# A change to a kernel

A Trainium2 kernel in raw Bass. Each change is traced through the code before it is run; then its result is given, and at the end why.

## The inputs

From the reference program:

~~~python
kernel_name = 'mk_decoder_postln_d1_seqx_r8_6a2b5c'
~~~

The reference program's inputs, by name, type and shape:

~~~text
x: float32 [32, 64, 128]
ctx_512: float32 [32, 64, 64]
itok_BxS2xS_0_7: int32 [32, 64, 64]
L0_attn_log_dt: float32 [128]
L0_attn_A_real: float32 [128, 32]
L0_attn_A_imag: float32 [128, 32]
L0_attn_C_real: float32 [128, 32]
L0_attn_C_imag: float32 [128, 32]
L0_attn_D: float32 []
L0_xattn_proj_in: float32 [8, 256, 128]
L0_xattn_proj_out: float32 [8, 128, 256]
L0_ffn_W1: float32 [128, 512]
L0_ffn_b1: float32 [512]
L0_ffn_quantum_phases: float32 [512]
L0_ffn_quantum_weights_real: float32 [512]
L0_ffn_quantum_weights_imag: float32 [512]
L0_ffn_W2: float32 [512, 128]
L0_ffn_b2: float32 [128]
~~~

## The kernel

This version passes the check below. Parts that the changes do not touch are left out, as marked.

~~~python
from contextlib import ExitStack
import concourse.bass as bass
from concourse import mybir
F32 = mybir.dt.float32
F32R = mybir.dt.float32r
I32 = mybir.dt.int32
ALU = mybir.AluOpType
ACT = mybir.ActivationFunctionType
AX_X = mybir.AxisListType.X
P = 128
TWO_PI_HI = 6.28125
TWO_PI_LO = 0.0019353071795864769
INV_TWO_PI = 0.15915494309189535
ROUND = 12582912.0
PI_BELOW = 3.1415925
TWO_PI_BELOW = 6.283185
EPS = 1e-5
def view(ap, dims, shift=0):
    return bass.AP(ap.tensor, ap.offset + shift, [list(ap.ap[0])] + [list(d) for d in dims])
SLOTS = {
    "y_turn": -16, "z1": -15, "stats1": -14, "var1": -13, "rstd1": -12, "norm1a": -11, "norm1b": -10,
    "xt_turn": -9, "xt_high": -8, "xt_low": -7,
# ... lines 23 to 28 left out
PER_BLOCK = {"f_first", "f_turn", "f_hid", "f_frac", "f_sine", "f_mix", "f_high", "f_low", "f_second"}
F_STEP = (4, 4, 3, 1)
def s4d_moe_ffn_decoder(nc, x, x_rev, gate_w, gate_id, s4d_par, w_in, w_out, w1, w2, ffn_par,
                        kpad, gates, y_dram, out):
    T = x.shape[1]
    L = gate_w.shape[0] // 2
    H = x.shape[0]
    N = (s4d_par.shape[1] - 2) // 4
    B = T // L
    E, F = gates.shape[0], w1.shape[1]
    NB = w_in.shape[1] // P
    DH = NB // E
    GT = 512
    G = T // GT
    TG = GT // P
    BG = GT // L
    FB = F // P
    LAG = 4
    RING = 5
    JC = 4
    HH = H // 2 // JC
    HQ = H // 4
    assert H == P and L == 64 and B == 32 and FB == 4 and NB == 16 and G == 4 and N == 32 and E == 8
    with ExitStack() as ctx:
        def sb(name, shape, dt=F32):
            return ctx.enter_context(nc.sbuf_tensor(name, shape, dt))
        def sem(name):
            return ctx.enter_context(nc.semaphore(name))
        GS = E * GT
        NGB = 3
# ... lines 59 to 61 left out
        win_raw, wout_raw = gate_g[1][:, 0:NB * P], gate_g[1][:, NB * P:2 * NB * P]
        ids = gate_g[2][:, 0:1024].bitcast(I32)
        gws = gate_g[2][:, 1024:2048]
        mask = [gate_g[2][:, 2048 + 1024 * i:3072 + 1024 * i] for i in range(2)]
        tbuf = sb("tbuf", [P, H // 2 * L])
        toep = tbuf[:, :].rearrange("p (h l) -> p h l", l=L)
        hid = [tbuf[:, 512 * i:512 * i + 512] for i in range(FB)]
        turn = [tbuf[:, 2048 + 512 * i:2560 + 512 * i] for i in range(FB)]
        xs = sb("xs", [P, T])
        scr = sb("scr", [P, 7168])
        xrev = scr[:, 0:2048]
        gsum = scr[:, 2048:4096]
        y_gelu = scr[:, 4096:6144]
        w1_raw = scr[:, 6144:6656]
        w2_raw = scr[:, 6656:7168]
        gated = [scr[:, 512 * i:512 * i + 512] for i in range(RING)]
        whole = [scr[:, 2560 + 512 * i:3072 + 512 * i] for i in range(2)]
        o_sb = scr[:, 6144:6656]
        y_sb = scr[:, 6656:7168]
        fin = scr[:, 5120:5632]
        y_t = [scr[:, 4096 + 512 * i:4608 + 512 * i] for i in range(2)]
        xt_h, xt_l = sb("xt_h", [P, T], F32R), sb("xt_l", [P, T], F32R)
        win_h, win_l = sb("win_h", [P, NB * P], F32R), sb("win_l", [P, NB * P], F32R)
        wout_h, wout_l = sb("wout_h", [P, NB * P], F32R), sb("wout_l", [P, NB * P], F32R)
        w1_h, w1_l = sb("w1_h", [P, F], F32R), sb("w1_l", [P, F], F32R)
# ... lines 87 to 89 left out
        AR = 3
        act_h, act_l = sb("act_h", [P, AR, GT], F32R), sb("act_l", [P, AR, GT], F32R)
        ones = sb("ones", [P, P])
        ident = sb("ident", [P, P])
        pairs = sb("pairs", [P, 32])
        nhalf = sb("nhalf", [P, TG])
        warm = sb("warm", [P, 1])
        kp = sb("kp", [P, 2 * L])
        fc = sb("fc", [P, 4 * FB + 1])
        s4 = sb("s4", [P, 4 * N + 2])
        ar, ai, cr, ci = (s4[:, N * i:N * i + N] for i in range(4))
        ldt, dsk = s4[:, 4 * N:4 * N + 1], s4[:, 4 * N + 1:4 * N + 2]
        NA = N + FB
        ang, kturn, rest, sn, sh, cs, tq = (sb(n, [P, NA]) for n in ("ang", "kturn", "rest", "sn", "sh", "cs", "tq"))
        dt_ = sb("dt_", [P, 1])
        ea, dre, mag, zm, are, den, inv, t0, t1, t2, t3, nr, ni = (
            sb(n, [P, N]) for n in ("ea", "dre", "mag", "zm", "are", "den", "inv", "t0", "t1", "t2", "t3", "nr", "ni"))
        qpow = sb("qpow", [P, 8 * 2 * N])
        ppow = sb("ppow", [P, 8 * 2 * N])
        xn2 = [scr[:, 3584:4096], scr[:, 5632:6144], ppow[:, :]]
# ... lines 110 to 112 left out
        tp = sb("tp", [P, 4 * 2 * N])
        tr = sb("tr", [P, 4 * 2 * N])
        cff, tbias = sb("cff", [P, FB]), sb("tbias", [P, FB])
# ... lines 116 to 121 left out
        bank = ctx.enter_context(nc.psum_tensor("bank", [P, 8, 512], F32))
        o_ps, y_ps = bank[:, 0, :], bank[:, 3, :]
        HR = 3
        h_ps = [bank[:, 4 + i, :] for i in range(HR)]
        def f_ps(m):
            return h_ps[m % FB - 2] if m >= FB * G - 2 else bank[:, 1 + m % 2, :]
        t_ps = bank[:, 7, :]
        names = """par ids gws xrev x win wout w1 w2 ffn kpad ystore gstore store
            cst exp dre mag rest sin zm zhi inv den pp pq red kp qpow
            whi wlo mask gsum gev conv gelu yturn z1 var1 rstd1 xn1 xt xth xtl
            in gated hi lo out oev ot z2 var2 rstd2 xn2 x2t x2h x2l
            fin turn whole fev frac sine mix ah ahp al fout yev yt z3 var3 rstd3 res dchain pchain stats1 stats2 stats3"""
        S = {n: sem("s_" + n) for n in names.split()}
        s_toep = [sem(f"s_toep{c}") for c in range(4)]
        s_gate = [[sem(f"s_gate{g}_{i}") for i in range(2)] for g in range(G)]
        s_yload = [sem(f"s_yload{g}") for g in range(G)]
        s_stats = [S["stats1"], S["stats2"], S["stats3"]]
        s_var, s_rstd = [S["var1"], S["var2"], S["var3"]], [S["rstd1"], S["rstd2"], S["rstd3"]]
        def grp(t, g):
            return t[:, g * GT:(g + 1) * GT]
        def slot(stage, g, f=0):
            t = NB * g + SLOTS[stage]
            if stage in PER_BLOCK:
                return t + F_STEP[g] * f
            return t - (F_STEP[0] - F_STEP[g]) * (FB - 1) if SLOTS[stage] >= SLOTS["y_evac"] else t
        def due(stage, t):
            for g in range(G):
                if stage in PER_BLOCK:
                    for f in range(FB):
                        if slot(stage, g, f) == t:
                            return FB * g + f
                elif slot(stage, g) == t and (g > 0 or SLOTS[stage] > 0):
                    return g
            return None
        LAST_SLOT = slot("norm3", G - 1)
        turn_read = {"y_turn": S["z1"], "xt_turn": S["xtl"], "o_turn": S["z2"], "x2_turn": S["x2l"],
                     "out_turn": S["z3"]}
        turns = [(stage, g) for t in range(LAST_SLOT + 1) for stage in turn_read
                 if (g := due(stage, t)) is not None]
        block = ctx.enter_context(nc.Block())
        @block.sync
        def _(sp):
            sp.dma_start(s4[:, :], s4d_par).then_inc(S["par"], 16)
            sp.dma_start(fc[:, :], ffn_par).then_inc(S["ffn"], 16)
            sp.dma_start(ids, gate_id).then_inc(S["ids"], 16)
            sp.dma_start(gws, gate_w).then_inc(S["gws"], 16)
            sp.dma_start(xrev, x_rev).then_inc(S["xrev"], 16)
            sp.dma_start(xs[:, :], x).then_inc(S["x"], 16)
            sp.wait_ge(S["kp"], 1)
            sp.dma_start(kpad, kp[:, :]).then_inc(S["kpad"], 16)
            sp.wait_ge(S["kpad"], 16)
            for c in range(2):
                for r in range(2):
                    q = 2 * r + c
                    sp.dma_start(toep[L * r:L * r + L, HQ * c:HQ * c + HQ, :],
                                 bass.AP(kpad.tensor, 1 + q * HQ * 2 * L, [[1, L], [2 * L, HQ], [1, L]])) \
                        .then_inc(s_toep[2 * c + r], 16)
            sp.wait_ge(S["gev"], 2)
            for j in range(4):
                sp.dma_start(bass.AP(gates.tensor, j * T, [[T // 2, 2], [4 * T, 2], [1, T // 2]]),
                             gsum[32 * j:32 * j + 2, :].rearrange("q (a t) -> q a t", a=2)).then_inc(S["gstore"], 16)
            sp.wait_ge(S["gelu"], 2)
            for j in range(JC):
                sp.dma_start(bass.AP(y_dram.tensor, j * 2 * HH * L, [[H * L, B], [1, 2 * HH * L]]),
                             y_gelu[32 * j:32 * j + 32, :]).then_inc(S["ystore"], 16)
            sp.wait_ge(S["gstore"], 64)
            def load_gates(g, i):
                if g >= NGB:
                    sp.wait_ge(S["gated"], NB * (g - NGB + 1))
                half = E // 2
                sp.dma_start(gate_g[g % NGB][:, i * half * GT:(i + 1) * half * GT]
                             .rearrange("p (e t) -> p e t", e=half),
                             bass.AP(gates.tensor, i * half * T + g * GT, [[0, P], [T, half], [1, GT]])) \
                    .then_inc(s_gate[g][i], 16)
            def load_y(g):
                if g >= 2:
                    sp.wait_ge(S["yturn"], g - 1)
                sp.dma_start(y_t[g % 2].rearrange("h (b l) -> h b l", l=L),
                             bass.AP(y_dram.tensor, g * BG * H * L, [[L, H], [H * L, BG], [1, L]])) \
                    .then_inc(s_yload[g], 16)
            sp.wait_ge(S["red"], 1)
            load_gates(0, 0)
            sp.wait_ge(S["ystore"], 64)
            load_y(0)
            load_gates(0, 1)
            load_y(1)
            sp.wait_ge(S["wlo"], 10)
            load_gates(1, 0)
            load_gates(1, 1)
            load_y(2)
            sp.wait_ge(S["gsum"], 16)
            load_gates(2, 0)
            load_gates(2, 1)
            load_y(3)
            load_gates(3, 0)
            load_gates(3, 1)
            for g in range(G):
                sp.wait_ge(S["res"], g + 1)
                sp.dma_start(grp(out, g), fin).then_inc(S["store"], 16)
            sp.wait_ge(S["store"], 16 * G)
        @block.gpsimd
        def _(pool):
            chain = [0]
            def link(ins):
                chain[0] += 1
                ins.then_inc(S["pchain"], 1)
                pool.wait_ge(S["pchain"], chain[0])
            tt = nc.gpsimd.tensor_tensor
            nc.gpsimd.memset(pairs[:, :], 0.0).then_inc(S["cst"], 1)
            nc.gpsimd.memset(nhalf[:, :], -0.5).then_inc(S["cst"], 1)
            link(nc.gpsimd.memset(ones[:, :], 1.0))
            pool.wait_ge(S["cst"], 2)
            nc.gpsimd.affine_select(out=ident[:, :], in_=ones[:, :], compare_op=ALU.is_equal, fill=0.0,
                                    base=0, pattern=[[-1, P]], channel_multiplier=1).then_inc(S["cst"], 1)
            pool.wait_ge(S["cst"], 3)
            for q in range(2):
                nc.gpsimd.memset(pairs[L * q:L * q + L, q:q + 1], 1.0).then_inc(S["cst"], 1)
                pool.wait_ge(S["cst"], 4 + q)
            pool.wait_ge(S["par"], 16)
            pool.wait_ge(S["exp"], 1)
            nc.gpsimd.tensor_scalar(are[:, :], ea[:, :], -1.0, None, ALU.mult)
            tt(t0[:, :], ea[:, :], ea[:, :], ALU.mult)
            link(tt(t1[:, :], ai, ai, ALU.mult))
            link(tt(den[:, :], t0[:, :], t1[:, :], ALU.add))
            nc.gpsimd.tensor_scalar(den[:, :], den[:, :], 0.5, None, ALU.mult).then_inc(S["den"], 1)
            pool.wait_ge(S["zm"], 1)
            zc = qpow[:, 3 * N:4 * N]
            tt(t0[:, :], cr, zm[:, :], ALU.mult)
            tt(t1[:, :], ci, zc, ALU.mult)
            tt(t2[:, :], ci, zm[:, :], ALU.mult)
            link(tt(t3[:, :], cr, zc, ALU.mult))
            tt(nr[:, :], t0[:, :], t1[:, :], ALU.add)
            link(tt(ni[:, :], t2[:, :], t3[:, :], ALU.subtract))
            tt(t0[:, :], nr[:, :], are[:, :], ALU.mult)
            tt(t1[:, :], ni[:, :], ai, ALU.mult)
            tt(t2[:, :], ni[:, :], are[:, :], ALU.mult)
            link(tt(t3[:, :], nr[:, :], ai, ALU.mult))
            tt(nr[:, :], t0[:, :], t1[:, :], ALU.add)
            link(tt(ni[:, :], t2[:, :], t3[:, :], ALU.subtract))
            pool.wait_ge(S["inv"], 1)
            tt(ppow[:, 0:N], nr[:, :], inv[:, :], ALU.mult)
            link(tt(ppow[:, N:2 * N], ni[:, :], inv[:, :], ALU.mult))
            for i, m in enumerate((1, 2, 4)):
                pool.wait_ge(S["zhi"], i + 1)
                src = ppow[:, 0:2 * N * m]
                yr = zhi[:, 2 * N * i:2 * N * i + N]
# ... lines 268 to 283 left out
            def weight_low(dst, raw, high, w, i):
                tt(dst[:, w], raw[:, w], high[:, w].bitcast(F32), ALU.subtract).then_inc(S["wlo"], 1)
            i = 0
            for dst, raw, high, count in ((win_l, win_raw, win_h, 4), (wout_l, wout_raw, wout_h, 4),
                                          (w1_l, w1_raw, w1_h, 1), (w2_l, w2_raw, w2_h, 1)):
                pool.wait_ge(S["whi"], {4: 1 + (dst is wout_l), 1: 3 + (dst is w2_l)}[count])
                for c in range(count):
                    weight_low(dst, raw, high, slice(512 * c, 512 * c + 512), i)
                    i += 1
            def inv_std(k, g):
                pool.wait_ge(s_var[k], g + 1)
                if k != 1:
                    link(tt(rs[k][:, :], ve[k][:, :], nhalf[:, :], ALU.pow))
                    tt(shift[k][:, :], nmean[k][:, :], rs[k][:, :], ALU.mult).then_inc(s_rstd[k], 1)
                else:
                    tt(rs[k][:, :], ve[k][:, :], nhalf[:, :], ALU.pow).then_inc(s_rstd[k], 1)
            def low(n):
                pool.wait_ge(S["hi"], n + 1)
                if n >= RING:
                    pool.wait_ge(S["out"], n - RING + 1)
                tt(hb_l[:, n % RING, :], gated[n % RING], hb_h[:, n % RING, :].bitcast(F32), ALU.subtract) \
                    .then_inc(S["lo"], 1)
            inv_std(0, 0)
            for t in range(LAST_SLOT + 1):
# ... lines 308 to 310 left out
                        inv_std(k, g)
                if t < NB * G:
                    low(t)
                elif (m := due("f_high", t)) is not None:
                    pool.wait_ge(S["mix"], m + 1)
                    pool.wait_ge(S["fout"], m - AR + 1)
                    nc.gpsimd.tensor_scalar(act_h[:, m % AR, :], hid[m % FB], 0.0, None, ALU.max) \
                        .then_inc(S["ahp"], 1)
        @block.scalar
        def _(act):
            av = nc.scalar.activation
            act.dma_start(win_raw, w_in).then_inc(S["win"], 16)
            act.dma_start(wout_raw, w_out).then_inc(S["wout"], 16)
            act.dma_start(w1_raw, w1).then_inc(S["w1"], 16)
            act.dma_start(w2_raw, w2).then_inc(S["w2"], 16)
            act.wait_ge(S["cst"], 5)
            av(warm[:, :], nhalf[:, 0:1], ACT.Exp)
            act.wait_ge(S["par"], 16)
            av(dt_[:, :], ldt, ACT.Exp)
            av(ea[:, :], ar, ACT.Exp).then_inc(S["exp"], 1)
            act.wait_ge(S["dre"], 1)
            av(mag[:, :], dre[:, :], ACT.Exp).then_inc(S["mag"], 1)
            act.wait_ge(S["rest"], 1)
            av(sn[:, :], rest[:, :], ACT.Sin)
            av(sh[:, :], rest[:, :], ACT.Sin, scale=0.5).then_inc(S["sin"], 1)
            for arrived, dst, raw in (("win", win_h, win_raw), ("wout", wout_h, wout_raw), ("w1", w1_h, w1_raw),
                                      ("w2", w2_h, w2_raw)):
                act.wait_ge(S[arrived], 16)
                av(dst[:, :], raw, ACT.Copy).then_inc(S["whi"], 1)
            for a in range(2):
                act.wait_ge(S["gsum"], 8 * (a + 1))
                av(gsum[:, 1024 * a:1024 * a + 1024], bank[:, 4 + 2 * a:6 + 2 * a, :].rearrange("p a b -> p (a b)"),
                   ACT.Copy).then_inc(S["gev"], 1)
            for c in range(2):
                act.wait_ge(S["conv"], c + 1)
                av(view(y_gelu, [[2 * GT, 2], [1, GT]], c * GT), bank[:, 2 * c:2 * c + 2, :], ACT.Gelu) \
                    .then_inc(S["gelu"], 1)
            def normalise(buf, k, g, done, tiles=range(TG)):
                act.wait_ge(s_rstd[k], g + 1)
                for c in tiles:
                    last = av(buf[:, c * P:(c + 1) * P], buf[:, c * P:(c + 1) * P], ACT.Identity,
                              bias=shift[k][:, c:c + 1], scale=rs[k][:, c:c + 1])
                last.then_inc(done, 1)
            def xt_high(g):
                act.wait_ge(S["xt"], g + 1)
                av(grp(xt_h, g), t_ps, ACT.Copy).then_inc(S["xth"], 1)
# ... lines 357 to 359 left out
            def high(n):
                act.wait_ge(S["gated"], n + 1)
                if n >= RING:
                    act.wait_ge(S["out"], n - RING + 1)
                av(hb_h[:, n % RING, :], gated[n % RING], ACT.Copy).then_inc(S["hi"], 1)
            def f_turn(m):
                f = m % FB
                act.wait_ge(S["fin"], m + 1)
                if m >= FB:
                    act.wait_ge(S["al"], m - FB + 1)
                av(turn[f], f_ps(m), ACT.Identity, bias=tbias[:, f:f + 1], scale=0.1 * INV_TWO_PI) \
                    .then_inc(S["turn"], 1)
                act.wait_ge(S["turn"], m + 1)
                if m >= 2:
                    act.wait_ge(S["frac"], m - 1)
                av(whole[m % 2], turn[f], ACT.Copy, bias=ROUND).then_inc(S["whole"], 1)
            def f_hid(m):
                f = m % FB
                av(hid[f], f_ps(m), ACT.Identity, bias=fc[:, 3 * FB + f:3 * FB + f + 1]).then_inc(S["fev"], 1)
            def f_sine(m):
                act.wait_ge(S["frac"], m + 1)
                av(turn[m % FB], turn[m % FB], ACT.Sin, scale=-TWO_PI_BELOW).then_inc(S["sine"], 1)
            def f_high(m):
                act.wait_ge(S["mix"], m + 1)
                if m >= AR:
                    act.wait_ge(S["fout"], m - AR + 1)
                av(act_h[:, m % AR, :], hid[m % FB], ACT.Relu).then_inc(S["ah"], 1)
            for t in range(LAST_SLOT + 1):
# ... lines 388 to 399 left out
                if (g := due("x2_high", t)) is not None:
                    act.wait_ge(S["x2t"], g + 1)
                    if g >= 1:
                        act.wait_ge(S["fin"], FB * g)
                    av(x2_h[:, :], t_ps, ACT.Copy).then_inc(S["x2h"], 1)
                if (m := due("f_high", t)) is not None and t < NB * G:
                    f_high(m)
                if (m := due("f_sine", t)) is not None:
                    f_sine(m)
# ... lines 409 to 412 left out
                if (g := due("y_evac", t)) is not None:
                    act.wait_ge(S["fout"], FB * (g + 1))
                    if g >= 1:
                        act.wait_ge(S["yt"], g)
                    av(y_sb, y_ps, ACT.Identity, bias=fc[:, 4 * FB:4 * FB + 1]).then_inc(S["yev"], 1)
                if (g := due("norm3", t)) is not None:
                    normalise(fin, 2, g, S["res"])
        @block.vector
        def _(dve):
            chain = [0]
            def link(ins):
                chain[0] += 1
                ins.then_inc(S["dchain"], 1)
                dve.wait_ge(S["dchain"], chain[0])
            tt, ts, stt = nc.vector.tensor_tensor, nc.vector.tensor_scalar, nc.vector.scalar_tensor_tensor
            nc.vector.memset(kp[:, 0:L], 0.0)
            nc.vector.memset(qpow[:, 0:N], 1.0)
            link(nc.vector.memset(qpow[:, N:2 * N], 0.0))
            dve.wait_ge(S["par"], 16)
            dve.wait_ge(S["ffn"], 16)
            nc.vector.tensor_copy(ang[:, N:NA], fc[:, 0:FB])
            dve.wait_ge(S["exp"], 1)
            ts(dre[:, :], ea[:, :], dt_[:, 0:1], -1.0, ALU.mult, ALU.mult).then_inc(S["dre"], 1)
            link(ts(ang[:, 0:N], ai, dt_[:, 0:1], None, ALU.mult))
            link(ts(kturn[:, :], ang[:, :], INV_TWO_PI, ROUND, ALU.mult, ALU.add))
# ... lines 438 to 451 left out
            def square(dst, src):
                tt(td[:, 0:2 * N], src, src, ALU.mult)
                link(stt(dst[:, N:2 * N], src[:, 0:N], 2.0, src[:, N:2 * N], ALU.mult, ALU.mult))
                return tt(dst[:, 0:N], td[:, 0:N], td[:, N:2 * N], ALU.subtract)
            def times(dst, src, by, m):
                s3 = [[2 * N, m], [N, 2], [1, N]]
                tt(view(td[:, :], s3), view(src, s3), view(by[:, 0:N], [[0, m], [0, 2], [1, N]]), ALU.mult)
                link(tt(view(te[:, :], s3), view(src, s3), view(by[:, N:2 * N], [[0, m], [0, 2], [1, N]]), ALU.mult))
                s2 = [[2 * N, m], [1, N]]
                tt(view(dst, s2), view(td[:, :], s2), view(te[:, :], s2, N), ALU.subtract)
                return tt(view(dst, s2, N), view(td[:, :], s2, N), view(te[:, :], s2), ALU.add)
            def q_(c, m=1):
                return qpow[:, 2 * N * c:2 * N * (c + m)]
# ... lines 465 to 470 left out
            link(times(q_(3), q_(2), q_(1), 1))
            times(q_(5, 3), q_(1, 3), q_(4), 3).then_inc(S["qpow"], 1)
            dve.wait_ge(S["qpow"], 1)
            tt(tq[:, 0:FB], cs[:, N:NA], fc[:, FB:2 * FB], ALU.mult)
            link(tt(kturn[:, 0:FB], sn[:, N:NA], fc[:, 2 * FB:3 * FB], ALU.mult))
            link(tt(tq[:, 0:FB], tq[:, 0:FB], kturn[:, 0:FB], ALU.add))
            stt(cff[:, :], tq[:, 0:FB], 0.1, fc[:, 2 * FB:3 * FB], ALU.mult, ALU.mult)
            link(ts(tbias[:, :], rest[:, N:NA], INV_TWO_PI, None, ALU.mult))
            link(stt(tbias[:, :], fc[:, 3 * FB:4 * FB], 0.1 * INV_TWO_PI, tbias[:, :], ALU.mult, ALU.add))
            for a, m, need in ((0, 4, 2), (4, 2, 3)):
                dve.wait_ge(S["pp"], need)
                part = prod[:, 16 * N * a:16 * N * (a + m)]
# ... lines 483 to 488 left out
            nc.vector.tensor_reduce(kp[:, L + 48:L + 64], view(prod[:, 6 * 16 * N:8 * 16 * N], [[2 * N, 16], [1, N]]),
                                    AX_X, ALU.add).then_inc(S["red"], 1)
            dve.wait_ge(S["red"], 1)
            ts(kp[:, L:L + 1], kp[:, L:L + 1], dsk, None, ALU.add).then_inc(S["kp"], 1)
            dve.wait_ge(S["ids"], 16)
            dve.wait_ge(S["gws"], 16)
            for e in range(E):
                if e >= 2:
                    dve.wait_ge(S["gsum"], 2 * (e - 1))
                stt(mask[e % 2], ids, float(e), gws, ALU.is_equal, ALU.mult).then_inc(S["mask"], 1)
            def stats(src, k):
                for c in range(TG):
                    last = nc.vector.bn_stats(stat[k][:, c, :], src[:, c * P:(c + 1) * P])
                last.then_inc(s_stats[k], 1)
            def variance(k, g):
                dve.wait_ge(s_stats[k], g + 1)
                for c in range(TG):
                    last = nc.vector.bn_aggr(mv[k][:, c, :], stat[k][:, c, :])
                link(last)
                if k != 1:
                    ts(nmean[k][:, :], view(mv[k][:, 0, :], [[2, TG]]), -1.0, None, ALU.mult)
                ts(ve[k][:, :], view(mv[k][:, 0, :], [[2, TG]], 1), EPS, None, ALU.add).then_inc(s_var[k], 1)
            def normalise(buf, k, g, done):
                dve.wait_ge(s_rstd[k], g + 1)
                for c in range(TG):
                    last = ts(buf[:, c * P:(c + 1) * P], buf[:, c * P:(c + 1) * P], mv[k][:, c, 0:1],
                              rs[k][:, c:c + 1], ALU.subtract, ALU.mult)
                last.then_inc(done, 1)
            def add_gelu(g):
                dve.wait_ge(S["yturn"], g + 1)
                if g == 0:
                    dve.wait_ge(S["x"], 16)
                tt(grp(xs, g), t_ps, grp(xs, g), ALU.add).then_inc(S["z1"], 1)
            def xt_low(g):
                dve.wait_ge(S["xth"], g + 1)
                tt(grp(xt_l, g), t_ps, grp(xt_h, g).bitcast(F32), ALU.subtract).then_inc(S["xtl"], 1)
# ... lines 525 to 529 left out
            def gate_block(n):
                g, j = divmod(n, NB)
                if j % (NB // 2) == 0:
                    dve.wait_ge(s_gate[g][j // (NB // 2)], 16)
                dve.wait_ge(S["in"], n + 1)
                if n >= RING:
                    dve.wait_ge(S["hi"], n - RING + 1)
                    dve.wait_ge(S["lo"], n - RING + 1)
                e = j // DH
                stt(gated[n % RING], h_ps[n % HR], 0.0, gate_g[g % NGB][:, e * GT:(e + 1) * GT],
                    ALU.max, ALU.mult).then_inc(S["gated"], 1)
            def f_frac(m):
                dve.wait_ge(S["whole"], m + 1)
                stt(turn[m % FB], whole[m % 2], ROUND, turn[m % FB], ALU.subtract, ALU.subtract) \
                    .then_inc(S["frac"], 1)
            def f_mix(m):
                f = m % FB
                dve.wait_ge(S["sine"], m + 1)
                stt(hid[f], turn[f], cff[:, f:f + 1], hid[f], ALU.mult, ALU.add).then_inc(S["mix"], 1)
            HB = sum(slot("f_high", g, f) < NB * G for g in range(G) for f in range(FB))
            def f_low(m):
                if slot("f_high", *divmod(m, FB)) < NB * G:
                    dve.wait_ge(S["ah"], m + 1)
                else:
                    dve.wait_ge(S["ahp"], m + 1 - HB)
                if m >= AR:
                    dve.wait_ge(S["fout"], m - AR + 1)
                stt(act_l[:, m % AR, :], hid[m % FB], 0.0, act_h[:, m % AR, :].bitcast(F32),
                    ALU.max, ALU.subtract).then_inc(S["al"], 1)
            for t in range(LAST_SLOT + 1):
                if t < NB * G:
# ... lines 561 to 563 left out
                if (g := due("xt_low", t)) is not None:
                    xt_low(g)
                for k, z, src in ((0, "z1", lambda g: grp(xs, g)), (1, "z2", lambda g: xn2[g % 3]),
                                  (2, "z3", lambda g: fin)):
                    if (g := due(f"stats{k + 1}", t)) is not None:
                        dve.wait_ge(S[z], g + 1)
                        stats(src(g), k)
                    if (g := due(f"var{k + 1}", t)) is not None:
                        variance(k, g)
                if (g := due("z2", t)) is not None:
                    dve.wait_ge(S["ot"], g + 1)
                    tt(xn2[g % 3], t_ps, grp(xs, g), ALU.add).then_inc(S["z2"], 1)
                if (g := due("norm2", t)) is not None:
                    normalise(xn2[g % 3], 1, g, S["xn2"])
                if (g := due("x2_low", t)) is not None:
                    dve.wait_ge(S["x2h"], g + 1)
                    if g >= 1:
                        dve.wait_ge(S["fin"], FB * g)
                    tt(x2_l[:, :], t_ps, x2_h[:, :].bitcast(F32), ALU.subtract).then_inc(S["x2l"], 1)
                if (m := due("f_low", t)) is not None:
                    f_low(m)
# ... lines 585 to 587 left out
                    f_frac(m)
                if (g := due("z3", t)) is not None:
                    dve.wait_ge(S["yt"], g + 1)
                    if g >= 1:
                        dve.wait_ge(S["store"], 16 * g)
                    tt(fin, t_ps, xn2[g % 3], ALU.add).then_inc(S["z3"], 1)
        @block.tensor
        def _(pe):
            mm = nc.tensor.matmul
            pe.wait_ge(S["cst"], 5)
            for e in range(E):
                pe.wait_ge(S["mask"], e + 1)
                for i in range(2):
                    mm(bank[32 * (e % 4):32 * (e % 4) + 32, 4 + 2 * (e // 4) + i, :], pairs[:, :],
                       mask[e % 2][:, i * 512:(i + 1) * 512], start=True, stop=True).then_inc(S["gsum"], 1)
            pe.wait_ge(S["xrev"], 16)
            xr = xrev.rearrange("p (b h) -> p h b", b=B)
            for c in range(2):
                pe.wait_ge(s_toep[2 * c], 16)
                pe.wait_ge(s_toep[2 * c + 1], 16)
                for i in range(HH // 2):
                    for r in range(2):
                        for j in range(JC):
                            last = mm(bank[32 * j:32 * j + 32, 2 * c + r, i * L:(i + 1) * L],
                                      xr[L * r:L * r + L, HH * j + HH // 2 * c + i, :],
                                      toep[L * r:L * r + L, HQ * c + HH // 2 * j + i, :], start=True, stop=True)
                last.then_inc(S["conv"], 1)
            def three(dst, wh, wl, vh, vl, first, last):
                mm(dst, wh, vh, start=first, stop=False)
                mm(dst, wl, vh, start=False, stop=False)
                return mm(dst, wh, vl, start=False, stop=last)
            def turn4(dst, src, done):
                for c in range(TG):
                    last = nc.tensor.transpose(dst[:, c * P:(c + 1) * P], src[:, c * P:(c + 1) * P], ident[:, :])
                last.then_inc(S[done], 1)
            def y_turn(g):
                pe.wait_ge(s_yload[g], 16)
                turn4(t_ps, y_t[g % 2], "yturn")
            def xt_turn(g):
                pe.wait_ge(S["xn1"], 2 * g + 2)
                turn4(t_ps, grp(xs, g), "xt")
# ... lines 629 to 632 left out
            def before_read(stage, g):
                i = turns.index((stage, g))
                before, k = turns[i - 1] if i else ("xt_turn", 0)
                pe.wait_ge(turn_read[before], k + 1)
            def first_product(n):
                g, j = divmod(n, NB)
                if j == 0:
                    pe.wait_ge(S["xtl"], g + 1)
                if n >= HR:
                    pe.wait_ge(S["gated"], n - HR + 1)
                w = slice(j * P, (j + 1) * P)
                three(h_ps[n % HR], win_h[:, w], win_l[:, w], grp(xt_h, g), grp(xt_l, g), True, True) \
                    .then_inc(S["in"], 1)
            def second_product(n):
                g, j = divmod(n, NB)
                if n == 0:
                    pe.wait_ge(S["gelu"], 2)
                if j == 0 and g >= 1:
                    pe.wait_ge(S["oev"], g)
                pe.wait_ge(S["lo"], n + 1)
                w = slice(j * P, (j + 1) * P)
                r = n % RING
                three(o_ps, wout_h[:, w], wout_l[:, w], hb_h[:, r, :], hb_l[:, r, :], j == 0, j == NB - 1) \
                    .then_inc(S["out"], 1)
            def f_first(m):
                f = m % FB
                if f == 0:
                    pe.wait_ge(S["x2l"], m // FB + 1)
                if m >= FB * G - 2:
                    pe.wait_ge(S["gated"], NB * G)
                elif m >= 2:
                    pe.wait_ge(S["fev"], m - 1)
                w = slice(f * P, (f + 1) * P)
                three(f_ps(m), w1_h[:, w], w1_l[:, w], x2_h[:, :], x2_l[:, :], True, True) \
                    .then_inc(S["fin"], 1)
            def f_second(m):
                f = m % FB
                if f == 0 and m >= FB:
                    pe.wait_ge(S["yev"], m // FB)
                pe.wait_ge(S["al"], m + 1)
                w = slice(f * P, (f + 1) * P)
                r = m % AR
                three(y_ps, w2_h[:, w], w2_l[:, w], act_h[:, r, :], act_l[:, r, :], f == 0, f == FB - 1) \
                    .then_inc(S["fout"], 1)
# ... lines 677 to 703 left out
def kernel(**inputs):
# ... lines 705 to 714 left out
    def halves(v):
        return v.reshape(2, b // 2, l, l).transpose(0, 2, 1, 3).reshape(2 * l, t // 2)
    def blocks(v):
        return v.reshape(-1, 128).T
# ... lines 719 to 738 left out
    for name, v in laid.items():
        v = _np.ascontiguousarray(v)
        arrays[f"in_{name}_dram"] = v
        args.append(nc.dram_tensor(f"in_{name}_dram", v.shape, _mybir.dt.from_np(v.dtype), kind="ExternalInput").ap())
    fp32 = _mybir.dt.float32
    args.append(nc.dram_tensor("kpad", (h, 2 * l), fp32, kind="Internal").ap())
    args.append(nc.dram_tensor("gates", (experts, t), fp32, kind="Internal").ap())
    args.append(nc.dram_tensor("y_dram", (b, h, l), fp32, kind="Internal").ap())
    args.append(nc.dram_tensor("out_0_dram", (128, t), fp32, kind="ExternalOutput").ap())
# ... lines 748 to 752 left out
~~~

## The check

Each version is built for the chip and then run in the instruction-level simulator with its race detector on. The run must end, and the outputs must be finite and agree with the reference within bounds. A version can fail by a data race, a semaphore race, a deadlock, NaN or inf, wrong values, a read of memory that it has not written, or a refusal by the build. The simulator fills memory that was never written with NaN and refuses most reads of bytes that still belong to an earlier tile.

## Change 1, to the kernel above

~~~diff
--- before.py
+++ after.py
@@ -64,7 +64,7 @@
         gws = gate_g[2][:, 1024:2048]
         mask = [gate_g[2][:, 2048 + 1024 * i:3072 + 1024 * i] for i in range(2)]
         tbuf = sb("tbuf", [P, H // 2 * L])
-        toep = tbuf[:, :].rearrange("p (h l) -> p h l", l=L)
+        toep = tbuf[:, :].rearrange("p (c v) -> p c v", c=2)
         hid = [tbuf[:, 512 * i:512 * i + 512] for i in range(FB)]
         turn = [tbuf[:, 2048 + 512 * i:2560 + 512 * i] for i in range(FB)]
         xs = sb("xs", [P, T])
@@ -78,8 +78,8 @@
         whole = [scr[:, 2560 + 512 * i:3072 + 512 * i] for i in range(2)]
         o_sb = scr[:, 6144:6656]
         y_sb = scr[:, 6656:7168]
-        fin = scr[:, 5120:5632]
         y_t = [scr[:, 4096 + 512 * i:4608 + 512 * i] for i in range(2)]
+        fin = [scr[:, 5120:5632], y_t[0]]
         xt_h, xt_l = sb("xt_h", [P, T], F32R), sb("xt_l", [P, T], F32R)
         win_h, win_l = sb("win_h", [P, NB * P], F32R), sb("win_l", [P, NB * P], F32R)
         wout_h, wout_l = sb("wout_h", [P, NB * P], F32R), sb("wout_l", [P, NB * P], F32R)
@@ -95,6 +95,7 @@
         nhalf = sb("nhalf", [P, TG])
         warm = sb("warm", [P, 1])
         kp = sb("kp", [P, 2 * L])
+        kt = sb("kt", [L, P])
         fc = sb("fc", [P, 4 * FB + 1])
         s4 = sb("s4", [P, 4 * N + 2])
         ar, ai, cr, ci = (s4[:, N * i:N * i + N] for i in range(4))
@@ -102,8 +103,8 @@
         NA = N + FB
         ang, kturn, rest, sn, sh, cs, tq = (sb(n, [P, NA]) for n in ("ang", "kturn", "rest", "sn", "sh", "cs", "tq"))
         dt_ = sb("dt_", [P, 1])
-        ea, dre, mag, zm, are, den, inv, t0, t1, t2, t3, nr, ni = (
-            sb(n, [P, N]) for n in ("ea", "dre", "mag", "zm", "are", "den", "inv", "t0", "t1", "t2", "t3", "nr", "ni"))
+        ea, dre, mag, zm, are, den, inv, t0, t1, t2, t3 = (
+            sb(n, [P, N]) for n in ("ea", "dre", "mag", "zm", "are", "den", "inv", "t0", "t1", "t2", "t3"))
         qpow = sb("qpow", [P, 8 * 2 * N])
         ppow = sb("ppow", [P, 8 * 2 * N])
         xn2 = [scr[:, 3584:4096], scr[:, 5632:6144], ppow[:, :]]
@@ -126,7 +127,7 @@
         def f_ps(m):
             return h_ps[m % FB - 2] if m >= FB * G - 2 else bank[:, 1 + m % 2, :]
         t_ps = bank[:, 7, :]
-        names = """par ids gws xrev x win wout w1 w2 ffn kpad ystore gstore store
+        names = """nhalf kzero kturn kt par ids gws xrev x win wout w1 w2 ffn kpad ystore gstore
             cst exp dre mag rest sin zm zhi inv den pp pq red kp qpow
             whi wlo mask gsum gev conv gelu yturn z1 var1 rstd1 xn1 xt xth xtl
             in gated hi lo out oev ot z2 var2 rstd2 xn2 x2t x2h x2l
@@ -134,6 +135,7 @@
         S = {n: sem("s_" + n) for n in names.split()}
         s_toep = [sem(f"s_toep{c}") for c in range(4)]
         s_gate = [[sem(f"s_gate{g}_{i}") for i in range(2)] for g in range(G)]
+        s_store = [sem(f"s_store{i}") for i in range(2)]
         s_yload = [sem(f"s_yload{g}") for g in range(G)]
         s_stats = [S["stats1"], S["stats2"], S["stats3"]]
         s_var, s_rstd = [S["var1"], S["var2"], S["var3"]], [S["rstd1"], S["rstd2"], S["rstd3"]]
@@ -154,6 +156,8 @@
                     return g
             return None
         LAST_SLOT = slot("norm3", G - 1)
+        TB = 2 * FB + 1
+        TE = G * FB - 2
         turn_read = {"y_turn": S["z1"], "xt_turn": S["xtl"], "o_turn": S["z2"], "x2_turn": S["x2l"],
                      "out_turn": S["z3"]}
         turns = [(stage, g) for t in range(LAST_SLOT + 1) for stage in turn_read
@@ -163,28 +167,37 @@
         def _(sp):
             sp.dma_start(s4[:, :], s4d_par).then_inc(S["par"], 16)
             sp.dma_start(fc[:, :], ffn_par).then_inc(S["ffn"], 16)
+            sp.wait_ge(S["kzero"], 1)
+            sp.dma_start(bass.AP(kpad.tensor, 0, [[2 * L * HQ, 4], [L, HQ], [1, L]]), kp[:, 0:L]) \
+                .then_inc(S["kpad"], 16)
             sp.dma_start(ids, gate_id).then_inc(S["ids"], 16)
             sp.dma_start(gws, gate_w).then_inc(S["gws"], 16)
+            sp.dma_start(win_raw, w_in).then_inc(S["win"], 16)
+            sp.dma_start(wout_raw, w_out).then_inc(S["wout"], 16)
             sp.dma_start(xrev, x_rev).then_inc(S["xrev"], 16)
+            sp.dma_start(w1_raw, w1).then_inc(S["w1"], 16)
+            sp.dma_start(w2_raw, w2).then_inc(S["w2"], 16)
             sp.dma_start(xs[:, :], x).then_inc(S["x"], 16)
-            sp.wait_ge(S["kp"], 1)
-            sp.dma_start(kpad, kp[:, :]).then_inc(S["kpad"], 16)
-            sp.wait_ge(S["kpad"], 16)
+            sp.wait_ge(S["kt"], 1)
+            sp.dma_start(bass.AP(kpad.tensor, L * HQ, [[HQ, L], [2 * L * HQ, 4], [1, HQ]]),
+                         kt[:, :].rearrange("l (q h) -> l q h", q=4)).then_inc(S["kpad"], 16)
+            sp.wait_ge(S["kpad"], 32)
             for c in range(2):
                 for r in range(2):
-                    q = 2 * r + c
-                    sp.dma_start(toep[L * r:L * r + L, HQ * c:HQ * c + HQ, :],
-                                 bass.AP(kpad.tensor, 1 + q * HQ * 2 * L, [[1, L], [2 * L, HQ], [1, L]])) \
+                    sp.dma_start(toep[L * r:L * r + L, c, :],
+                                 bass.AP(kpad.tensor, (2 * r + c) * 2 * L * HQ + HQ, [[HQ, L], [1, L * HQ]])) \
                         .then_inc(s_toep[2 * c + r], 16)
             sp.wait_ge(S["gev"], 2)
             for j in range(4):
                 sp.dma_start(bass.AP(gates.tensor, j * T, [[T // 2, 2], [4 * T, 2], [1, T // 2]]),
                              gsum[32 * j:32 * j + 2, :].rearrange("q (a t) -> q a t", a=2)).then_inc(S["gstore"], 16)
-            sp.wait_ge(S["gelu"], 2)
-            for j in range(JC):
-                sp.dma_start(bass.AP(y_dram.tensor, j * 2 * HH * L, [[H * L, B], [1, 2 * HH * L]]),
-                             y_gelu[32 * j:32 * j + 32, :]).then_inc(S["ystore"], 16)
-            sp.wait_ge(S["gstore"], 64)
+            for c in range(2):
+                sp.wait_ge(S["gelu"], c + 1)
+                for j in range(JC):
+                    sp.dma_start(bass.AP(y_dram.tensor, (j * 2 * HH + HH // 2 * c) * L,
+                                         [[H * L, B], [HH * L, 2], [1, HH // 2 * L]]),
+                                 view(y_gelu[32 * j:32 * j + 32, :], [[HH * L, 2], [1, HH // 2 * L]],
+                                      HH // 2 * L * c)).then_inc(S["ystore"], 16)
             def load_gates(g, i):
                 if g >= NGB:
                     sp.wait_ge(S["gated"], NB * (g - NGB + 1))
@@ -199,10 +212,11 @@
                 sp.dma_start(y_t[g % 2].rearrange("h (b l) -> h b l", l=L),
                              bass.AP(y_dram.tensor, g * BG * H * L, [[L, H], [H * L, BG], [1, L]])) \
                     .then_inc(s_yload[g], 16)
+            sp.wait_ge(S["ystore"], 16 * 2 * JC)
+            load_y(0)
+            sp.wait_ge(S["gstore"], 64)
             sp.wait_ge(S["red"], 1)
             load_gates(0, 0)
-            sp.wait_ge(S["ystore"], 64)
-            load_y(0)
             load_gates(0, 1)
             load_y(1)
             sp.wait_ge(S["wlo"], 10)
@@ -217,8 +231,9 @@
             load_gates(3, 1)
             for g in range(G):
                 sp.wait_ge(S["res"], g + 1)
-                sp.dma_start(grp(out, g), fin).then_inc(S["store"], 16)
-            sp.wait_ge(S["store"], 16 * G)
+                sp.dma_start(grp(out, g), fin[g % 2]).then_inc(s_store[g % 2], 16)
+            for i in range(2):
+                sp.wait_ge(s_store[i], 16 * G // 2)
         @block.gpsimd
         def _(pool):
             chain = [0]
@@ -227,16 +242,16 @@
                 ins.then_inc(S["pchain"], 1)
                 pool.wait_ge(S["pchain"], chain[0])
             tt = nc.gpsimd.tensor_tensor
+            nc.gpsimd.memset(nhalf[:, :], -0.5).then_inc(S["nhalf"], 1)
             nc.gpsimd.memset(pairs[:, :], 0.0).then_inc(S["cst"], 1)
-            nc.gpsimd.memset(nhalf[:, :], -0.5).then_inc(S["cst"], 1)
             link(nc.gpsimd.memset(ones[:, :], 1.0))
-            pool.wait_ge(S["cst"], 2)
+            pool.wait_ge(S["cst"], 1)
             nc.gpsimd.affine_select(out=ident[:, :], in_=ones[:, :], compare_op=ALU.is_equal, fill=0.0,
                                     base=0, pattern=[[-1, P]], channel_multiplier=1).then_inc(S["cst"], 1)
-            pool.wait_ge(S["cst"], 3)
+            pool.wait_ge(S["cst"], 2)
             for q in range(2):
                 nc.gpsimd.memset(pairs[L * q:L * q + L, q:q + 1], 1.0).then_inc(S["cst"], 1)
-                pool.wait_ge(S["cst"], 4 + q)
+                pool.wait_ge(S["cst"], 3 + q)
             pool.wait_ge(S["par"], 16)
             pool.wait_ge(S["exp"], 1)
             nc.gpsimd.tensor_scalar(are[:, :], ea[:, :], -1.0, None, ALU.mult)
@@ -244,23 +259,23 @@
             link(tt(t1[:, :], ai, ai, ALU.mult))
             link(tt(den[:, :], t0[:, :], t1[:, :], ALU.add))
             nc.gpsimd.tensor_scalar(den[:, :], den[:, :], 0.5, None, ALU.mult).then_inc(S["den"], 1)
+            tt(t0[:, :], cr, are[:, :], ALU.mult)
+            tt(t1[:, :], ci, ai, ALU.mult)
+            tt(t2[:, :], ci, are[:, :], ALU.mult)
+            link(tt(t3[:, :], cr, ai, ALU.mult))
+            nri = tp[:, 0:2 * N]
+            tt(nri[:, 0:N], t0[:, :], t1[:, :], ALU.add)
+            link(tt(nri[:, N:2 * N], t2[:, :], t3[:, :], ALU.subtract))
+            pool.wait_ge(S["inv"], 1)
+            pair = [[N, 2], [1, N]]
+            link(tt(view(nri, pair), view(nri, pair), view(inv[:, :], [[0, 2], [1, N]]), ALU.mult))
             pool.wait_ge(S["zm"], 1)
             zc = qpow[:, 3 * N:4 * N]
-            tt(t0[:, :], cr, zm[:, :], ALU.mult)
-            tt(t1[:, :], ci, zc, ALU.mult)
-            tt(t2[:, :], ci, zm[:, :], ALU.mult)
-            link(tt(t3[:, :], cr, zc, ALU.mult))
-            tt(nr[:, :], t0[:, :], t1[:, :], ALU.add)
-            link(tt(ni[:, :], t2[:, :], t3[:, :], ALU.subtract))
-            tt(t0[:, :], nr[:, :], are[:, :], ALU.mult)
-            tt(t1[:, :], ni[:, :], ai, ALU.mult)
-            tt(t2[:, :], ni[:, :], are[:, :], ALU.mult)
-            link(tt(t3[:, :], nr[:, :], ai, ALU.mult))
-            tt(nr[:, :], t0[:, :], t1[:, :], ALU.add)
-            link(tt(ni[:, :], t2[:, :], t3[:, :], ALU.subtract))
-            pool.wait_ge(S["inv"], 1)
-            tt(ppow[:, 0:N], nr[:, :], inv[:, :], ALU.mult)
-            link(tt(ppow[:, N:2 * N], ni[:, :], inv[:, :], ALU.mult))
+            nz, nc_ = tr[:, 0:2 * N], tr[:, 2 * N:4 * N]
+            tt(view(nz, pair), view(nri, pair), view(zm[:, :], [[0, 2], [1, N]]), ALU.mult)
+            link(tt(view(nc_, pair), view(nri, pair), view(zc, [[0, 2], [1, N]]), ALU.mult))
+            tt(ppow[:, 0:N], nz[:, 0:N], nc_[:, N:2 * N], ALU.add)
+            link(tt(ppow[:, N:2 * N], nz[:, N:2 * N], nc_[:, 0:N], ALU.subtract))
             for i, m in enumerate((1, 2, 4)):
                 pool.wait_ge(S["zhi"], i + 1)
                 src = ppow[:, 0:2 * N * m]
@@ -293,6 +308,8 @@
             def inv_std(k, g):
                 pool.wait_ge(s_var[k], g + 1)
                 if k != 1:
+                    if k == 2 and g >= 1:
+                        pool.wait_ge(S["res"], g)
                     link(tt(rs[k][:, :], ve[k][:, :], nhalf[:, :], ALU.pow))
                     tt(shift[k][:, :], nmean[k][:, :], rs[k][:, :], ALU.mult).then_inc(s_rstd[k], 1)
                 else:
@@ -311,7 +328,7 @@
                         inv_std(k, g)
                 if t < NB * G:
                     low(t)
-                elif (m := due("f_high", t)) is not None:
+                if (m := due("f_high", t)) is not None and TB <= m < TE:
                     pool.wait_ge(S["mix"], m + 1)
                     pool.wait_ge(S["fout"], m - AR + 1)
                     nc.gpsimd.tensor_scalar(act_h[:, m % AR, :], hid[m % FB], 0.0, None, ALU.max) \
@@ -319,11 +336,7 @@
         @block.scalar
         def _(act):
             av = nc.scalar.activation
-            act.dma_start(win_raw, w_in).then_inc(S["win"], 16)
-            act.dma_start(wout_raw, w_out).then_inc(S["wout"], 16)
-            act.dma_start(w1_raw, w1).then_inc(S["w1"], 16)
-            act.dma_start(w2_raw, w2).then_inc(S["w2"], 16)
-            act.wait_ge(S["cst"], 5)
+            act.wait_ge(S["nhalf"], 1)
             av(warm[:, :], nhalf[:, 0:1], ACT.Exp)
             act.wait_ge(S["par"], 16)
             av(dt_[:, :], ldt, ACT.Exp)
@@ -337,6 +350,8 @@
                                       ("w2", w2_h, w2_raw)):
                 act.wait_ge(S[arrived], 16)
                 av(dst[:, :], raw, ACT.Copy).then_inc(S["whi"], 1)
+            act.wait_ge(S["kturn"], 1)
+            av(kt[:, :], bank[0:L, 0, 0:P], ACT.Copy).then_inc(S["kt"], 1)
             for a in range(2):
                 act.wait_ge(S["gsum"], 8 * (a + 1))
                 av(gsum[:, 1024 * a:1024 * a + 1024], bank[:, 4 + 2 * a:6 + 2 * a, :].rearrange("p a b -> p (a b)"),
@@ -369,6 +384,8 @@
                     act.wait_ge(S["al"], m - FB + 1)
                 av(turn[f], f_ps(m), ACT.Identity, bias=tbias[:, f:f + 1], scale=0.1 * INV_TWO_PI) \
                     .then_inc(S["turn"], 1)
+                if m >= TB:
+                    return
                 act.wait_ge(S["turn"], m + 1)
                 if m >= 2:
                     act.wait_ge(S["frac"], m - 1)
@@ -402,7 +419,7 @@
                     if g >= 1:
                         act.wait_ge(S["fin"], FB * g)
                     av(x2_h[:, :], t_ps, ACT.Copy).then_inc(S["x2h"], 1)
-                if (m := due("f_high", t)) is not None and t < NB * G:
+                if (m := due("f_high", t)) is not None and not TB <= m < TE:
                     f_high(m)
                 if (m := due("f_sine", t)) is not None:
                     f_sine(m)
@@ -416,7 +433,7 @@
                         act.wait_ge(S["yt"], g)
                     av(y_sb, y_ps, ACT.Identity, bias=fc[:, 4 * FB:4 * FB + 1]).then_inc(S["yev"], 1)
                 if (g := due("norm3", t)) is not None:
-                    normalise(fin, 2, g, S["res"])
+                    normalise(fin[g % 2], 2, g, S["res"])
         @block.vector
         def _(dve):
             chain = [0]
@@ -425,7 +442,7 @@
                 ins.then_inc(S["dchain"], 1)
                 dve.wait_ge(S["dchain"], chain[0])
             tt, ts, stt = nc.vector.tensor_tensor, nc.vector.tensor_scalar, nc.vector.scalar_tensor_tensor
-            nc.vector.memset(kp[:, 0:L], 0.0)
+            nc.vector.memset(kp[:, 0:L], 0.0).then_inc(S["kzero"], 1)
             nc.vector.memset(qpow[:, 0:N], 1.0)
             link(nc.vector.memset(qpow[:, N:2 * N], 0.0))
             dve.wait_ge(S["par"], 16)
@@ -471,12 +488,6 @@
             link(times(q_(3), q_(2), q_(1), 1))
             times(q_(5, 3), q_(1, 3), q_(4), 3).then_inc(S["qpow"], 1)
             dve.wait_ge(S["qpow"], 1)
-            tt(tq[:, 0:FB], cs[:, N:NA], fc[:, FB:2 * FB], ALU.mult)
-            link(tt(kturn[:, 0:FB], sn[:, N:NA], fc[:, 2 * FB:3 * FB], ALU.mult))
-            link(tt(tq[:, 0:FB], tq[:, 0:FB], kturn[:, 0:FB], ALU.add))
-            stt(cff[:, :], tq[:, 0:FB], 0.1, fc[:, 2 * FB:3 * FB], ALU.mult, ALU.mult)
-            link(ts(tbias[:, :], rest[:, N:NA], INV_TWO_PI, None, ALU.mult))
-            link(stt(tbias[:, :], fc[:, 3 * FB:4 * FB], 0.1 * INV_TWO_PI, tbias[:, :], ALU.mult, ALU.add))
             for a, m, need in ((0, 4, 2), (4, 2, 3)):
                 dve.wait_ge(S["pp"], need)
                 part = prod[:, 16 * N * a:16 * N * (a + m)]
@@ -490,6 +501,12 @@
                                     AX_X, ALU.add).then_inc(S["red"], 1)
             dve.wait_ge(S["red"], 1)
             ts(kp[:, L:L + 1], kp[:, L:L + 1], dsk, None, ALU.add).then_inc(S["kp"], 1)
+            tt(tq[:, 0:FB], cs[:, N:NA], fc[:, FB:2 * FB], ALU.mult)
+            link(tt(kturn[:, 0:FB], sn[:, N:NA], fc[:, 2 * FB:3 * FB], ALU.mult))
+            link(tt(tq[:, 0:FB], tq[:, 0:FB], kturn[:, 0:FB], ALU.add))
+            stt(cff[:, :], tq[:, 0:FB], 0.1, fc[:, 2 * FB:3 * FB], ALU.mult, ALU.mult)
+            link(ts(tbias[:, :], rest[:, N:NA], INV_TWO_PI, None, ALU.mult))
+            link(stt(tbias[:, :], fc[:, 3 * FB:4 * FB], 0.1 * INV_TWO_PI, tbias[:, :], ALU.mult, ALU.add))
             dve.wait_ge(S["ids"], 16)
             dve.wait_ge(S["gws"], 16)
             for e in range(E):
@@ -506,6 +523,8 @@
                     last = nc.vector.bn_aggr(mv[k][:, c, :], stat[k][:, c, :])
                 link(last)
                 if k != 1:
+                    if g >= 1:
+                        dve.wait_ge(s_rstd[k], g)
                     ts(nmean[k][:, :], view(mv[k][:, 0, :], [[2, TG]]), -1.0, None, ALU.mult)
                 ts(ve[k][:, :], view(mv[k][:, 0, :], [[2, TG]], 1), EPS, None, ALU.add).then_inc(s_var[k], 1)
             def normalise(buf, k, g, done):
@@ -539,19 +558,22 @@
                 stt(gated[n % RING], h_ps[n % HR], 0.0, gate_g[g % NGB][:, e * GT:(e + 1) * GT],
                     ALU.max, ALU.mult).then_inc(S["gated"], 1)
             def f_frac(m):
-                dve.wait_ge(S["whole"], m + 1)
+                if m < TB:
+                    dve.wait_ge(S["whole"], m + 1)
+                else:
+                    dve.wait_ge(S["turn"], m + 1)
+                    link(ts(whole[m % 2], turn[m % FB], ROUND, None, ALU.add))
                 stt(turn[m % FB], whole[m % 2], ROUND, turn[m % FB], ALU.subtract, ALU.subtract) \
                     .then_inc(S["frac"], 1)
             def f_mix(m):
                 f = m % FB
                 dve.wait_ge(S["sine"], m + 1)
                 stt(hid[f], turn[f], cff[:, f:f + 1], hid[f], ALU.mult, ALU.add).then_inc(S["mix"], 1)
-            HB = sum(slot("f_high", g, f) < NB * G for g in range(G) for f in range(FB))
             def f_low(m):
-                if slot("f_high", *divmod(m, FB)) < NB * G:
-                    dve.wait_ge(S["ah"], m + 1)
+                if TB <= m < TE:
+                    dve.wait_ge(S["ahp"], m + 1 - TB)
                 else:
-                    dve.wait_ge(S["ahp"], m + 1 - HB)
+                    dve.wait_ge(S["ah"], m + 1 if m < TB else m + 1 - (TE - TB))
                 if m >= AR:
                     dve.wait_ge(S["fout"], m - AR + 1)
                 stt(act_l[:, m % AR, :], hid[m % FB], 0.0, act_h[:, m % AR, :].bitcast(F32),
@@ -564,7 +586,7 @@
                 if (g := due("xt_low", t)) is not None:
                     xt_low(g)
                 for k, z, src in ((0, "z1", lambda g: grp(xs, g)), (1, "z2", lambda g: xn2[g % 3]),
-                                  (2, "z3", lambda g: fin)):
+                                  (2, "z3", lambda g: fin[g % 2])):
                     if (g := due(f"stats{k + 1}", t)) is not None:
                         dve.wait_ge(S[z], g + 1)
                         stats(src(g), k)
@@ -588,13 +610,15 @@
                     f_frac(m)
                 if (g := due("z3", t)) is not None:
                     dve.wait_ge(S["yt"], g + 1)
-                    if g >= 1:
-                        dve.wait_ge(S["store"], 16 * g)
-                    tt(fin, t_ps, xn2[g % 3], ALU.add).then_inc(S["z3"], 1)
+                    if g >= 2:
+                        dve.wait_ge(s_store[g % 2], 16 * (g // 2))
+                    tt(fin[g % 2], t_ps, xn2[g % 3], ALU.add).then_inc(S["z3"], 1)
         @block.tensor
         def _(pe):
             mm = nc.tensor.matmul
-            pe.wait_ge(S["cst"], 5)
+            pe.wait_ge(S["cst"], 4)
+            pe.wait_ge(S["kp"], 1)
+            nc.tensor.transpose(bank[0:L, 0, 0:P], kp[:, L:2 * L], ident[:, :]).then_inc(S["kturn"], 1)
             for e in range(E):
                 pe.wait_ge(S["mask"], e + 1)
                 for i in range(2):
@@ -610,7 +634,7 @@
                         for j in range(JC):
                             last = mm(bank[32 * j:32 * j + 32, 2 * c + r, i * L:(i + 1) * L],
                                       xr[L * r:L * r + L, HH * j + HH // 2 * c + i, :],
-                                      toep[L * r:L * r + L, HQ * c + HH // 2 * j + i, :], start=True, stop=True)
+                                      view(toep[L * r:L * r + L, c, :], [[HQ, L]], HH // 2 * j + i), start=True, stop=True)
                 last.then_inc(S["conv"], 1)
             def three(dst, wh, wl, vh, vl, first, last):
                 mm(dst, wh, vh, start=first, stop=False)
~~~

### Trace

1. The hunks in order:
- `toep` is viewed as [P, 2, 2048].
- `fin` becomes two buffers, scr 5120:5632 and `y_t[0]` (4096:4608).
- `kt` [64,128] is added; `nr` and `ni` go (net +256 B).
- Semaphores `nhalf`, `kzero`, `kturn`, `kt` and `s_store[2]` are added; `store` goes. TB = 9, TE = 14.
- SP: a zero store to `kpad`, weight loads moved from ACT, a transposed `kpad` store, four toep loads, split y stores, reordered loads, alternating output stores.
- Pool: `cst` counts lowered, coefficient algebra reordered through `tp`/`tr`, a `res` wait in `inv_std`, `f_high` for m 9..13.
- ACT: `nhalf` wait, copy of bank 0 to `kt`, early return in `f_turn`, `f_high` for other m.
- DVE: `kzero`, the `cff`/`tbias` block moved, a wait on `s_rstd`, `whole` computed for m ≥ 9, new `f_low` counts, z3 on two buffers.
- PE: a transpose into bank 0, strided conv operand.

2. `kpad` layout. L=64, HQ=32, 2·L·HQ=4096. The zero store covers q·4096+[0,2048). The kt store writes q·4096+2048+32l+h. Together they fill all 16384 elements. A toep load reads q·4096+32+32p+v, v<2048; at q=3, p=63 the last is 16383, in bounds. So toep[p, c, 32l+h] is row 1+p+l of channel h, what the old toep[p,h,l] held. Conv takes stride 32 with shift 8j+i ≤ 31, matching old channel HQ·c+8j+i. Values agree.

3. Does the zero store have legal operands? Destination [4,32,64], source [128,64]: both 8192 elements, but unequal ranks. The source's partitions stay in dim 0, as the Trainium skill's DMA rules require, and every value is zero, so pairing cannot matter. Whether the builder insists on equal ranks is not shown; it remains a small uncertainty. The source bytes are memset before `kzero`, and later DVE writes go to kp[:, L:].

4. `kpad` counting: two DMAs add 16 each and the only wait is 32, so no partial value is relied on. The kt store covers bytes disjoint from the zeros.

5. PE transpose: kp[:, 64:128] is [128,64], ident [128,128], output [64,128] fp32 in bank 0. `cst` now has four increments: pairs, ident and two pair columns, each waited for by Pool before the next; PE waits 4. `kp` is incremented after `red`. ACT waits `kturn`, reads bank 0, increments `kt`; conv writes bank 0 only after s_toep, which follows `kt`. Meanwhile PE writes banks 4..7. No bank conflict. No cycle: `kp` comes before masks on DVE, and SP issues ids, gws and all weights before waiting for `kt`.

6. Who orders Pool's later read of `nhalf` in `inv_std`, now that Pool's wait on `cst` no longer counts that memset? ACT waits `nhalf` ≥ 1, then issues its Exps and increments `exp`; Pool waits `exp` ≥ 1. The memset is therefore ordered through ACT.

7. Pool algebra. Old: c·(zm − i·zc)·(are − i·ai)·inv. New nri = (cr·are+ci·ai, ci·are−cr·ai), times inv, then real nri0·zm+nri1·zc and imaginary nri1·zm−nri0·zc. Same product. Links fall after t3, after nri, after the inv multiply, after nc_ and after the ppow pair. t0 is rewritten only after the linked den add. `tp` and `tr` hold 8N columns; at most 4N are used, and they are finished at the link after the ppow pair. Lines 268-283 are left out, but they follow that link.

8. y stores. Gelu half c writes columns 1024r+512c+[0,512); the store for c reads exactly these after gelu ≥ c+1, so the other half may still be written. DRAM target (32j+8c)·64 + 1024r + x gives channel 32j+16r+8c+i, as before. Eight stores total 128, and load_y(0), which overwrites scr 4096:4608, waits 128. load_gates(0,0) still follows `gstore` 64 and `red`. The moved tbias block uses tq, kturn, rest, sn, cs and fc, none of them printed as part of gate_g.

9. Does fin[1] collide with y_t[0]? Its last load is group 2, read by y_turn(2), which raises yturn to 3. DVE waits for that in z1(2) at slot 17. z3(1) comes after group 1's 16 blocks and its FFN, well past slot 32, on the same DVE queue. Ordered. xn2[0] ends at 4096 and y_t[1] begins at 4608, so neither overlaps.

10. Stores: z3(2) waits s_store[0] ≥ 16 and z3(3) waits s_store[1] ≥ 16. The next store on each semaphore needs that z3, so increments cannot mix. Final waits are 32 each. The removed `store` wait also protected the norm-3 statistics. Now variance waits rstd ≥ g before rewriting nmean and ve, and inv_std(2,g) waits res ≥ g before rewriting rs and shift, which ACT reads. For g=3 and g=2 the late stages lie 16−9+3 = 10 slots apart, so norm3(2) plausibly precedes that wait; res(2) needs only rstd3(2), already issued. No cycle.

11. f_high counts. ACT does m 0..8, giving ah 1..9; Pool does 9..13, giving ahp 1..5; ACT does 14 and 15, giving 10 and 11. f_low waits ah 9 at m=8, ahp 1 at m=9, ahp 5 at m=13, ah 10 at m=14, ah 11 at m=15. All match. Slot m%3 passes from ACT to Pool at m=9: fout ≥ 7 means product 6 is finished and, through al, f_low(6) too. At m=14 ACT waits fout ≥ 12, covering Pool's m=11. hid reuse goes through al, which follows ahp.

12. Can Pool stall `low` by waiting on mix inside the main loop? Pool issues low(t) first. DVE's work to slot t needs lo only through t−RING+1, already supplied, so DVE reaches f_mix. The f slots are among the left-out lines; ACT formerly waited the same way after high. No cycle appears.

13. DVE rounding for m ≥ 9: waits turn m+1, writes whole, links, then subtracts. The link closes the same-engine read after write. The old reader of whole[m%2] is an earlier f_frac on DVE, and ACT wrote whole last at m=8, consumed by f_frac(8). fp32 addition of ROUND gives the same rounding. tbias and cff precede the masks on DVE, with links, and ACT's reads follow through fin.

14. Forecast: no fault found. The riskiest new access is z3(1) into y_t[0], closed by `dve.wait_ge(S["yturn"], g + 1)` in `add_gelu` for g=2. The remaining doubt is the unequal ranks of the zero store and the left-out slots.

Verdict before the run: it passes the check (chance of passing: 82 in 100).

### Result

The version passed the check.

## Why change 1 passed

A near version failed with a semaphore race:

~~~text
SemaphoreRace: DVE (I-1560) waits for semaphore $117 s_store >= 16, which can be met by SP (I-108) (incremented it to 16) and also by SP (I-110) (incremented it to 32): on hardware the wait may pass after either.
~~~

From that version to this one:

~~~diff
--- before.py
+++ after.py
@@ -128,5 +128,5 @@
             return h_ps[m % FB - 2] if m >= FB * G - 2 else bank[:, 1 + m % 2, :]
         t_ps = bank[:, 7, :]
-        names = """nhalf kzero kturn kt par ids gws xrev x win wout w1 w2 ffn kpad ystore gstore store
+        names = """nhalf kzero kturn kt par ids gws xrev x win wout w1 w2 ffn kpad ystore gstore
             cst exp dre mag rest sin zm zhi inv den pp pq red kp qpow
             whi wlo mask gsum gev conv gelu yturn z1 var1 rstd1 xn1 xt xth xtl
@@ -136,4 +136,5 @@
         s_toep = [sem(f"s_toep{c}") for c in range(4)]
         s_gate = [[sem(f"s_gate{g}_{i}") for i in range(2)] for g in range(G)]
+        s_store = [sem(f"s_store{i}") for i in range(2)]
         s_yload = [sem(f"s_yload{g}") for g in range(G)]
         s_stats = [S["stats1"], S["stats2"], S["stats3"]]
@@ -231,6 +232,7 @@
             for g in range(G):
                 sp.wait_ge(S["res"], g + 1)
-                sp.dma_start(grp(out, g), fin[g % 2]).then_inc(S["store"], 16)
-            sp.wait_ge(S["store"], 16 * G)
+                sp.dma_start(grp(out, g), fin[g % 2]).then_inc(s_store[g % 2], 16)
+            for i in range(2):
+                sp.wait_ge(s_store[i], 16 * G // 2)
         @block.gpsimd
         def _(pool):
@@ -307,4 +309,6 @@
                 pool.wait_ge(s_var[k], g + 1)
                 if k != 1:
+                    if k == 2 and g >= 1:
+                        pool.wait_ge(S["res"], g)
                     link(tt(rs[k][:, :], ve[k][:, :], nhalf[:, :], ALU.pow))
                     tt(shift[k][:, :], nmean[k][:, :], rs[k][:, :], ALU.mult).then_inc(s_rstd[k], 1)
@@ -520,4 +524,6 @@
                 link(last)
                 if k != 1:
+                    if g >= 1:
+                        dve.wait_ge(s_rstd[k], g)
                     ts(nmean[k][:, :], view(mv[k][:, 0, :], [[2, TG]]), -1.0, None, ALU.mult)
                 ts(ve[k][:, :], view(mv[k][:, 0, :], [[2, TG]], 1), EPS, None, ALU.add).then_inc(s_var[k], 1)
@@ -606,5 +612,5 @@
                     dve.wait_ge(S["yt"], g + 1)
                     if g >= 2:
-                        dve.wait_ge(S["store"], 16 * (g - 1))
+                        dve.wait_ge(s_store[g % 2], 16 * (g // 2))
                     tt(fin[g % 2], t_ps, xn2[g % 3], ALU.add).then_inc(S["z3"], 1)
         @block.tensor
~~~

The riskiest place is the reuse of the two output buffers. With `fin` doubled, the store of group 1 no longer has to wait for the store of group 0, so two output DMAs can be in flight together. The near version counted both on one semaphore, and its message says so: the DVE wait `s_store >= 16` "can be met by SP (I-108)" and also "by SP (I-110)". DVE could then overwrite `fin[0]` while its own store was still reading it.

This version gives each buffer its own semaphore: `.then_inc(s_store[g % 2], 16)`. Before z3 of groups 2 and 3 DVE runs `dve.wait_ge(s_store[g % 2], 16 * (g // 2))`, that is 16 on s_store[0] and 16 on s_store[1]. The second store on each semaphore needs `res` of that group, which follows z3 and so follows the wait; no other increment can meet it. The end waits for 32 on each.

The message faults a wait for one store's count that another store in flight can meet, and the Trainium skill's DMA page gives the remedy: one semaphore per in-flight slot. The same step also added the waits on `s_rstd` and `res` that guard the norm-3 statistics once z3 no longer waits for the preceding store; no printed run shows what happens without them.

On a chip. No chip run of this version is shown, and a pass in the simulator leaves that open.

The trace in hindsight. The forecast was right. Step 10 decided it: separate semaphores, waits of 16 and 16, final waits of 32 each. Step 10 says "rstd3(2), already issued" and "plausibly precedes"; this rests on slots that are left out, and the pass settles that no deadlock arises there. Step 11's "fout ≥ 7 means product 6 is finished" is right for m=9 (9 − 3 + 1). Step 12 also leaned on left-out slots. The unequal ranks of the zero store in step 3 were accepted by the build.

To carry over. When one output buffer becomes two, their stores can overlap and a wait counts only one of them, give each buffer's DMA its own semaphore, and check what else the old wait on the preceding store had ordered, such as the statistics shared by successive groups.
